# A change to a kernel

A Trainium2 kernel in Tile for eight cores. Each change is traced through the code before it is run; then its result is given, and at the end why.

## The inputs

From the reference program:

~~~python
kernel_name = 'mk_adj_preln_d1_adj_r2_1dba7e'
_drawn_inputs = setup_float32
def setup_float32(seed: int=0):
    np.random.seed(seed)
    _w = jnp.asarray
    def _rec_inputs():
        import jax
        import jax.numpy as jnp
        _gk = jax.random.key(0)
        x = -0.0002928 + 1 * jax.random.normal(jax.random.fold_in(_gk, 1), (4096, 256), jnp.float32)
        _a = jax.random.bernoulli(jax.random.fold_in(_gk, 2), 0.000488281, (4096, 4096))
        _a = jnp.logical_or(_a, jnp.swapaxes(_a, -1, -2))
        _a = jnp.logical_or(_a, jnp.eye(4096, dtype=bool))
        _af = _a.astype(jnp.float32)
        _af = _af * jax.random.uniform(jax.random.fold_in(_gk, 3), (4096, 4096), jnp.float32, 0.05, 1)
        adj = _af
        return (x, adj)
    x, adj = _rec_inputs()
    def _L0_gnn_setup():
        import jax, jax.numpy as jnp
        import numpy as np
        N = 4096
        DIN = 256
        DOUT = 256
        key = jax.random.key(0)
        k1, k2, k3 = jax.random.split(key, 3)
        x = jax.random.normal(k1, (N, DIN), dtype=jnp.float32)
        adj = jax.random.uniform(k2, (N, N), dtype=jnp.float32)
        W = jax.random.normal(k3, (DIN, DOUT), dtype=jnp.float32) * (1.0 / np.sqrt(DIN))
        b = jnp.zeros((DOUT,), dtype=jnp.float32)
        return {'x': x, 'adj': adj, 'W': W, 'b': b}
    _L0_gnn_all = _L0_gnn_setup()
    _L0_gnn_in = {k: v for k, v in _L0_gnn_all.items() if k in ('W', 'b')}
    del _L0_gnn_all
    return {'x': x, 'adj': adj, 'L0_gnn_W': _L0_gnn_in['W'], 'L0_gnn_b': _L0_gnn_in['b']}
def setup_float32(seed=0):
    import zlib
    import numpy as np
    out = dict(_drawn_inputs(seed))
    spreads = {'L0_gnn_b': (0.0, 0.1)}
    factors = {}
    for name, (base, spread) in spreads.items():
        noise = np.random.default_rng([zlib.crc32(name.encode()), seed]).standard_normal(out[name].shape)
        drawn = base * np.exp(spread * noise) if base else spread * noise
        out[name] = jnp.asarray(drawn.astype(out[name].dtype))
    for name, factor in factors.items():
        out[name] = (out[name] * factor).astype(out[name].dtype)
    return out
def setup_inputs():
    return {k: jnp.asarray(v).astype(jnp.bfloat16) for k, v in setup_float32(0).items()}
~~~

## The kernel

This version passes the check below.

~~~python
import numpy as np
import concourse.bass as bass
import concourse.tile as tile
from concourse import mybir
from concourse.libnrt import (
    PhysicalAddress,
    get_dma_mask_from_physical,
    logical_to_physical_core_id,
)
N, D, P = 4096, 256, 128
BF = mybir.dt.bfloat16
F32 = mybir.dt.float32
AF = mybir.ActivationFunctionType
OP = mybir.AluOpType
ET = mybir.EngineType
TINY = 1.3e-35
QMIN = 3.7e-18
def input_shard_spec():
    return {"adj": (("core_b", "hbm", "core_a"), None)}
def kernel(tc, ins, outs):
    nc = tc.nc
    x, adj, W, b = ins["x"], ins["adj"], ins["L0_gnn_W"], ins["L0_gnn_b"]
    out = outs[0]
    cst = np.zeros((P, 292), np.float32)
    cst[:, :128] = np.eye(P)
    cst[:, 128:160] = np.tile(np.eye(32), (4, 1))
    cst[:, 160:164] = np.repeat(np.eye(4), 32, axis=0)
    cst[:4, 164:292] = np.repeat(np.eye(4), 32, axis=1)
    const_d = nc.inline_tensor(cst.astype(mybir.dt.np(BF)), name="const_tab")
    with (
        tc.sbuf_pool(name="const", bufs=1) as cp,
        tc.sbuf_pool(name="big", bufs=1) as bp,
        tc.sbuf_pool(name="work", bufs=2) as wp,
        tc.psum_pool(name="acc", bufs=1) as ap_,
        tc.psum_pool(name="ps", bufs=1) as pp,
        tc.psum_pool(name="small", bufs=1) as sp_,
    ):
        a_nat = [bp.tile([P, 4, 1024], BF, name=f"a_nat{s}") for s in range(4)]
        a_t = [bp.tile([P, 16, P, 2], BF, name=f"a_t{s}") for s in range(4)]
        x_own = bp.tile([P, 4, D], BF, name="x_own")
        x_res = bp.tile([P, 4, D], BF, name="x_res")
        hr = bp.tile([P, 4, D], BF, name="hr")
        ht = bp.tile([P, 8, P], BF, name="ht")
        p_own = [bp.tile([P, D], BF, name=f"p_own{s}") for s in range(4)]
        p_all = [bp.tile([P, 8, D], BF, name=f"p_all{s}") for s in range(4)]
        pg = [bp.tile([P, 8, D], BF, name=f"pg{s}") for s in range(4)]
        rs_all = [bp.tile([4, 8, 32], F32, name=f"rs_all{s}") for s in range(4)]
        gath = [bp.tile([P, 8, D], BF, name=f"gath{s}") for s in range(4)]
        o_sb = [bp.tile([P, D], BF, name=f"o_sb{s}") for s in range(4)]
        parts = [cp.tile([P, 4], F32, name=f"part{s}") for s in range(4)]
        part_b = cp.tile([P, 4], F32, name="part_b")
        d_all = [cp.tile([P, 8], F32, name=f"d_all{s}") for s in range(4)]
        d_own = cp.tile([P, 4], F32, name="d_own")
        bank = [ap_.tile([P, 512], F32, name=f"acc{s}") for s in range(4)]
        acc = [t[:, :D] for t in bank]
        col_ps = sp_.tile([P, 512], F32, name="col_ps")
        row_bank = sp_.tile([P, 128], F32, name="row_bank")
        row_ps = [row_bank[0:4, 32 * s : 32 * s + 32] for s in range(4)]
        pw3 = sp_.tile([P, 512], F32, name="pw3")
        oc = pw3[:, 256:260]
        cbf = cp.tile([P, 292], BF, name="cbf")
        cf = cp.tile([P, 164], F32, name="cf")
        ident = cbf[:, 0:128]
        fold = cf[:, 0:32]
        blk_t = cf[:, 32:36]
        blk = cf[0:4, 36:164]
        fold4 = cp.tile([P, 4, P], BF, name="fold4")
        rsc = cp.tile([P, 4], F32, name="rsc")
        q_own = [cp.tile([4, 32], F32, name=f"q{s}") for s in range(4)]
        w_sb = cp.tile([P, 2, D], BF, name="w_sb")
        b_bc = cp.tile([P, D], BF, name="b_bc")
        ones_c = cp.tile([4, 1], F32, name="ones_c")
        eps = cp.tile([P, 1], F32, name="eps")
        st = cp.tile([P, 4, 6], F32, name="st")
        mv = cp.tile([P, 4, 2], F32, name="mv")
        std = cp.tile([P, 4], F32, name="std")
        rstd = cp.tile([P, 4], F32, name="rstd")
        steps, by = [], {}
        def step(name, eng, dur, deps, prio, fn, at=0.0, lat=0.0):
            by[name] = dict(name=name, eng=eng, dur=dur, deps=list(deps), prio=prio, fn=fn, at=at, lat=lat)
            steps.append(by[name])
        def order():
            free, left, out_ = {}, list(steps), []
            done = {}
            while left:
                best = None
                for o in left:
                    if any(d not in done for d in o["deps"]):
                        continue
                    r = o["at"]
                    for d in o["deps"]:
                        p = by[d]
                        r = max(r, done[d] + p["lat"] + (0.06 if p["eng"] == o["eng"] else 0.16))
                    t = max(r, free.get(o["eng"], 0.0))
                    k = (t, o["prio"])
                    if best is None or k < best[0]:
                        best = (k, o, t)
                (_, _), o, t = best
                out_.append((t, o))
                left.remove(o)
                done[o["name"]] = t + o["dur"]
                free[o["eng"]] = t + o["dur"]
            out_.sort(key=lambda to: to[0])
            return [o for _, o in out_]
        LOAD_AT = (11.8, 14.0, 14.8, 15.6, 16.4, 17.2, 18.45, 20.65, 21.45, 23.7, 24.5, 25.3, 27.5, 28.3, 29.1, 30.0)
        v, sc_, g, pe = nc.vector, nc.scalar, nc.gpsimd, nc.tensor
        a_rows = adj[:, :].rearrange("(m ii s) (q c) -> s m q ii c", m=4, ii=32, s=4, q=4)
        loads = []
        def sync_dep(inst, on, why):
            tc.add_manual_dep(
                inst.ins, on.ins.name,
                mybir.DependencyInfo(mybir.DependencyClass.Sync, mybir.DependencyReason.DATA),
                reason=why,
            )
        def load(eng, s, m):
            ld = eng.dma_start(out=a_nat[s][:, m, :], in_=a_rows[s, m])
            deep = 3 if 5 < len(loads) < 13 else 4
            if len(loads) >= deep:
                sync_dep(ld, loads[-deep], "keep the DMA queues short for the exchanges")
            loads.append(ld)
        def tr(s, m):
            dst = a_t[s][:, :, :, :].rearrange("p t r e -> p t (r e)").bitcast(F32)
            v.transpose(
                dst[:, :, 32 * m : 32 * m + 32].rearrange("p (r c) i -> p r c i", r=8),
                a_nat[s][:, m, :].bitcast(F32).rearrange("p (r i c) -> p r c i", r=8, i=32, c=2),
            )
        first = [0] * 4
        def unit(s, sc, js):
            c, e = divmod(sc, 2)
            for r in js:
                first[s] += 1
                pe.matmul(
                    acc[s], a_t[s][:, 2 * r + c, :, e], pg[sc][:, r, :],
                    start=(first[s] == 1), stop=(first[s] == 32),
                )
        RS = ("AAAA", "TTAA", "TTAA", "AAAH")
        def rs_pe(s, m):
            ms_ = [i for i in range(4) if RS[s][i] == "T"]
            for k in range(2):
                pe.matmul(
                    bank[3][:], fold4[:, m, :], a_nat[s][:, m, 512 * k : 512 * k + 512],
                    start=(m == ms_[0] and k == 0), stop=(m == ms_[-1] and k == 1),
                )
        def rs_act(s, m, lo, hi):
            junk = wp.tile([P, 1024], BF, name="junk", tag="junk")
            sc_.activation(
                junk[:, : hi - lo], a_nat[s][:, m, lo:hi], AF.Copy, accum_out=parts[s][:, m : m + 1]
            )
        def rs_red(s):
            junk = wp.tile([P, 512], BF, name="junk3", tag="junk3")
            sc_.activation(junk[:], bank[3][:], AF.Copy, accum_out=rsc[:, s : s + 1])
        fcs = [cp.tile([P, 32], F32, name=f"fc{s}") for s in range(4)]
        ms = [cp.tile([4, 32], F32, name=f"m{s}") for s in range(4)]
        rcs = [cp.tile([P, 8], F32, name=f"rc{s}") for s in range(4)]
        rco = cp.tile([P, 4], F32, name="rco")
        mos = [cp.tile([4, 4, 32], F32, name=f"mo{s}") for s in range(4)]
        def row_mm(s):
            ops = [(parts[s][:], fold)]
            if "T" in RS[s]:
                ops.append((blk_t, fcs[s][:]))
            if "H" in RS[s]:
                ops.append((part_b[:], fold))
            for k, (lhs, rhs) in enumerate(ops):
                pe.matmul(row_ps[s], lhs, rhs, start=k == 0, stop=k == len(ops) - 1)
        def send(k, dst, src):
            inc = cc.remote_dma_broadcast_einops(
                dst[:], src, remote_sem=cc.sems[k], repeat="R p f -> S p R f"
            )
            cc.wait_inc(cc.sems[k], inc, acquire=[dst[:]])
        def d_tr(s):
            for hh in range(2):
                vw = rs_all[s][:, 4 * hh : 4 * hh + 4, :].rearrange("p q j -> p (q j)")
                pe.transpose(col_ps[:, 8 * s + 4 * hh : 8 * s + 4 * hh + 4], vw, fold[0:4, 0:4])
        def msk(dst, src, rc):
            v.scalar_tensor_tensor(out=dst, in0=src, scalar=QMIN, in1=rc, op0=OP.is_gt, op1=OP.mult)
        def scale(e, s, r):
            src, dst, sca = p_all[s][:, r, :], pg[s][:, r, :], d_all[s][:, r : r + 1]
            if e == "A":
                sc_.activation(dst, src, AF.Copy, scale=sca)
            elif e == "P":
                g.tensor_scalar(out=dst, in0=src, scalar1=sca, scalar2=1.0, op0=OP.mult, op1=OP.mult)
            else:
                v.tensor_scalar(out=dst, in0=src, scalar1=sca, scalar2=None, op0=OP.mult)
        ht_ps = pp.tile([P, 8, P], BF, name="ht_ps")
        pws = {}
        def ln(s):
            v.tensor_scalar(
                out=hr[:, s, :], in0=x_own[:, s, :], scalar1=mv[:, s, 0:1], scalar2=0.0,
                op0=OP.subtract, op1=OP.max,
            )
        def h_tr(s):
            for c in range(2):
                pe.transpose(ht_ps[:, 2 * s + c, :], hr[:, s, 128 * c : 128 * c + 128], ident)
        def p_mm(s):
            pws[s] = (bank[s] if s < 3 else pw3)[:, :D]
            for c in range(2):
                pe.matmul(pws[s], ht[:, 2 * s + c, :], w_sb[:, c, :], start=(c == 0), stop=(c == 1))
        def fold_build():
            v.tensor_copy(cf[:], cbf[:, 128:292])
            for m in range(4):
                v.tensor_copy(fold4[:, m, 32 * m : 32 * m + 32], cbf[:, 128:160])
        X_AT, MM = 12.7, 0.24
        step("fold4", "D", 0.5, [], 0, fold_build, at=11.8)
        for s in range(4):
            gq = s // 2
            step(f"st{s}", "D", 0.335, ["fold4"], 1, lambda s=s: v.bn_stats(out=st[:, s, :], in_=x_own[:, s, :]), at=X_AT)
            step(f"ag{s}", "D", 0.075, [f"st{s}"], 0.9, lambda s=s: v.bn_aggr(out=mv[:, s, :], in_=st[:, s, :]))
            step(f"hr{s}", "D", 0.2, [f"ag{s}"], 0.8, lambda s=s: ln(s))
            step(f"htr{s}", "T", 0.22, [f"hr{s}"], 1, lambda s=s: h_tr(s))
            step(f"pmm{s}", "T", 2 * MM, [f"ht{gq}"], 1 if s < 2 else 14, lambda s=s: p_mm(s), at=13.6)
            step(
                f"pev{s}", "A", 0.36, [f"pmm{s}", f"rstd{gq}"], 1 if s < 2 else 14,
                lambda s=s: sc_.activation(
                    p_own[s][:], pws[s], AF.Copy, scale=rstd[:, s : s + 1]
                ),
            )
            step(
                f"psend{s}", "P", 0.05, [f"pev{s}"] + ([f"rsend{s - 1}"] if s else []), 1,
                lambda s=s: send(s, p_all[s], p_own[s][:]),
            )
            step(f"pdma{s}", f"P{s}", 0.0, [f"psend{s}"], 5, None, lat=3.2)
        for gq in range(2):
            sl = slice(2 * gq, 2 * gq + 2)
            dp = [f"ag{2 * gq}", f"ag{2 * gq + 1}"]
            step(f"std{gq}", "A", 0.2, dp, 0.5, lambda sl=sl: sc_.activation(std[:, sl], mv[:, sl, 1], AF.Sqrt, bias=eps[:]))
            step(f"rstd{gq}", "D", 0.09, [f"std{gq}"], 0.7, lambda sl=sl: v.reciprocal(rstd[:, sl], std[:, sl]))
            step(
                f"ht{gq}", "D", 0.33, [f"htr{2 * gq}", f"htr{2 * gq + 1}"], 0.6,
                lambda gq=gq: v.tensor_copy(ht[:, 4 * gq : 4 * gq + 4, :], ht_ps[:, 4 * gq : 4 * gq + 4, :]),
            )
        for k in range(26):
            step(
                f"warm{k}", "T", 0.2, ["fold4"], 99,
                lambda: pe.matmul(col_ps[:, 256:512], ident, fold4[:, 0:2, :].rearrange("p m i -> p (m i)"), start=True, stop=True),
                at=12.6 + 0.2 * k,
            )
        for n in range(16):
            s, m = divmod(n, 4)
            step(f"ld{n}", f"L{n}", 0.0, [], 6, None, at=LOAD_AT[n])
            step(f"tr{s}{m}", "D", 0.6, [f"ld{n}"], 20 + s, lambda s=s, m=m: tr(s, m))
            kind = RS[s][m]
            if kind == "T":
                prev = [f"rs{s}{m - 1}"] if m else [f"red{s - 1}"] if s and "T" in RS[s - 1] else []
                step(f"rs{s}{m}", "T", 0.53, [f"ld{n}", "fold4"] + prev, 10 + s, lambda s=s, m=m: rs_pe(s, m))
            elif kind == "A":
                step(f"rs{s}{m}", "A", 1.04, [f"ld{n}"], 10 + s, lambda s=s, m=m: rs_act(s, m, 0, 1024))
            else:
                step(f"rs{s}{m}", "A", 0.62, [f"ld{n}"], 10, lambda s=s, m=m: rs_act(s, m, 0, 512))
                step(
                    f"rs{s}{m}b", "D", 0.6, [f"ld{n}"], 5,
                    lambda s=s, m=m: v.tensor_reduce(
                        out=part_b[:, m : m + 1], in_=a_nat[s][:, m, 512:], op=OP.add, axis=mybir.AxisListType.X
                    ),
                )
        plans = ("DDDPDDDP", "DDDPDDPD", "DDDPDDPD", "DDDADDAP")
        cost = {"D": 0.2, "A": 0.4, "P": 0.45}
        for s in range(4):
            rs = [o for o in (f"rs{s}{m}{b_}" for m in range(4) for b_ in ("", "b")) if o in by and RS[s][int(o[3])] != "T"]
            if "T" in RS[s]:
                step(
                    f"red{s}", "A", 0.58, [f"rs{s}{m}" for m in range(4) if RS[s][m] == "T"], 2,
                    lambda s=s: rs_red(s),
                )
                step(
                    f"fc{s}", "A", 0.2, [f"red{s}"], 2,
                    lambda s=s: sc_.activation(fcs[s][:], fold, AF.Copy, scale=rsc[:, s : s + 1]),
                )
                rs.append(f"fc{s}")
            step(f"row{s}", "T", 0.1, rs, 2, lambda s=s: row_mm(s))
            step(
                f"mx{s}", "D", 0.1, [f"row{s}"], 2,
                lambda s=s: v.tensor_scalar(out=ms[s][:], in0=row_ps[s], scalar1=TINY, scalar2=None, op0=OP.max),
            )
            step(f"q{s}", "A", 0.12, [f"mx{s}"], 2, lambda s=s: sc_.activation(q_own[s][:], ms[s][:], AF.Sqrt))
            step(f"rsend{s}", "P", 0.05, [f"q{s}"], 0, lambda s=s: send(4 + s, rs_all[s], q_own[s][:]))
            step(f"rdma{s}", f"R{s}", 0.0, [f"rsend{s}"], 0, None, lat=1.6 if s < 3 else 0.7)
            step(f"dtr{s}", "T", 0.15, [f"rdma{s}"], 2, lambda s=s: d_tr(s))
            step(f"rc{s}", "D", 0.12, [f"dtr{s}"], 2, lambda s=s: v.reciprocal(rcs[s][:], col_ps[:, 8 * s : 8 * s + 8]))
            step(f"d{s}", "D", 0.08, [f"rc{s}"], 2, lambda s=s: msk(d_all[s][:], col_ps[:, 8 * s : 8 * s + 8], rcs[s][:]))
            for r in range(8):
                e = plans[s][r]
                step(
                    f"sc{s}{r}", e, cost[e], [f"d{s}", f"pdma{s}"], 8 + s + r / 10,
                    lambda e=e, s=s, r=r: scale(e, s, r),
                )
            step(
                f"mo{s}", "P", 0.41, [f"q{s}", f"psend{min(s + 1, 3)}"], 30,
                lambda s=s: g.tensor_tensor(
                    mos[s][:], blk.rearrange("p (m i) -> p m i", m=4),
                    q_own[s][:].unsqueeze(1).broadcast_to([4, 4, 32]), op=OP.mult,
                ),
            )
            step(
                f"oc{s}", "T", 0.1, [f"mo{s}"], 30,
                lambda s=s: pe.matmul(
                    oc[:, s : s + 1], mos[s][:].rearrange("p m i -> p (m i)"), ones_c[:], start=True, stop=True
                ),
            )
            for sc in range(4):
                for hf in range(2):
                    js = range(4 * hf, 4 * hf + 4)
                    dp = [f"tr{s}{m}" for m in range(4)] + [f"sc{sc}{r}" for r in js]
                    if s == 3:
                        dp.append("red2")
                    step(f"u{s}{sc}{hf}", "T", 4 * 0.131, dp, 40 + 4 * s + sc, lambda s=s, sc=sc, js=js: unit(s, sc, js))
        step("rco", "D", 0.09, [f"oc{s}" for s in range(4)], 30, lambda: v.reciprocal(rco[:], oc))
        step("down", "D", 0.08, ["rco"], 30, lambda: msk(d_own[:], oc, rco[:]))
        t1s = [cp.tile([P, D], F32, name=f"t1_{s}") for s in range(4)]
        for s in range(4):
            step(
                f"ep{s}", "D", 0.4, [f"u{s}{sc}{hf}" for sc in range(4) for hf in range(2)] + ["down"], 3,
                lambda s=s: v.scalar_tensor_tensor(
                    out=t1s[s][:], in0=acc[s], scalar=d_own[:, s : s + 1], in1=b_bc[:], op0=OP.mult, op1=OP.add
                ),
            )
            step(
                f"eq{s}", "D", 0.34, [f"ep{s}"], 3,
                lambda s=s: v.scalar_tensor_tensor(
                    out=o_sb[s][:], in0=t1s[s][:], scalar=0.0, in1=x_res[:, s, :], op0=OP.max, op1=OP.add
                ),
            )
        with (
            tc.collective(
                replica_groups=[list(range(8))],
                shared_outs=[*[t[:] for t in p_all], *[t[:] for t in rs_all], *[t[:] for t in gath]],
                sems=12,
            ) as cc,
            tc.manual_schedule(engines={ET.PE, ET.DVE, ET.Activation, ET.SP, ET.Pool}),
        ):
            pid = nc.sync.partition_id()
            load(nc.scalar, 0, 0)
            nc.scalar.dma_start(out=cbf[:], in_=const_d[:, :])
            nc.scalar.preload_act_table(AF.Sqrt)
            nc.gpsimd.dma_start(out=w_sb[:], in_=W[:, :].rearrange("(c p) d -> p c d", p=P))
            xq = x[:, :].rearrange("(q u) d -> q u d", q=4)[:, bass.ds(pid * P, P), :]
            nc.sync.dma_start(
                out=x_own[:].rearrange("p s d -> p (s d)"),
                in_=xq.rearrange("q (i s) d -> q i (s d)", s=4),
            )
            for n in range(1, 16):
                load(nc.sync, *divmod(n, 4))
            xr = nc.sync.dma_start(
                out=x_res[:],
                in_=x[bass.ds((pid & 3) * 1024 + (pid & 4) * 128, 512), :].rearrange("(u s) d -> u s d", s=4),
            )
            sync_dep(xr, loads[-1], "after the shard")
            nc.sync.dma_start(out=b_bc[:], in_=b[:].rearrange("(o d) -> o d", o=1).broadcast_to([P, D]))
            v.memset(fold4[:], 0.0)
            v.memset(ones_c[:], 1.0)
            v.memset(eps[:], 1e-5)
            v.memset(part_b[:], 0.0)
            for s in range(4):
                v.memset(parts[s][:], 0.0)
            for o in order():
                if o["fn"] is not None:
                    o["fn"]()
            ov = out[:, :].rearrange("(r u s) d -> s u r d", r=8, s=4, u=P)
            for arm in tc.SwitchCoreId([ET.Pool, ET.SP]):
                lg = arm.logical
                rank, base = lg % 8, lg - lg % 8
                blk_i = 2 * (rank % 4) + rank // 4
                root = logical_to_physical_core_id(base, arm.node_id_4, trn_type="TRN2")
                mask = get_dma_mask_from_physical(arm.pa.phys, root)
                pa = PhysicalAddress.from_phys(root)
                for s in range(4) if rank else ():
                    cc.remote_dma(
                        gath[s][:, blk_i, :], o_sb[s][:], remote_sem=cc.sems[8 + s],
                        pid=pa.pnc, routing_id=pa.rid, dma_engine_mask=mask,
                    )
                if rank == 0:
                    tot = sum(
                        get_dma_mask_from_physical(
                            logical_to_physical_core_id(base + k, arm.node_id_4, trn_type="TRN2"), root
                        ).bit_count()
                        for k in range(1, 8)
                    )
                    for s in range(4):
                        nc.sync.dma_start(out=ov[s, :, 0, :], in_=o_sb[s][:])
                        cc.wait_inc(cc.sems[8 + s], tot, acquire=[gath[s][:, 1:, :]])
                        nc.sync.dma_start(out=ov[s, :, 1:, :], in_=gath[s][:, 1:, :])
~~~

## The check

Each version is built for the chip and then run in the instruction-level simulator with its race detector on. The run must end, and the outputs must be finite and agree with the reference within bounds. A version can fail by a data race, a semaphore race, a deadlock, NaN or inf, wrong values, a read of memory that it has not written, or a refusal by the build. The simulator fills memory that was never written with NaN and refuses most reads of bytes that still belong to an earlier tile. Tile gives a tile its slot at its first write; tiles of one tag take their slots in the order in which the code first writes them, while other ready work may be reordered; a deadlock over slots is found when the kernel is built.

## Change 1, to the kernel above

~~~diff
--- before.py
+++ after.py
@@ -1,3 +1,4 @@
+import re
 import numpy as np
 import concourse.bass as bass
 import concourse.tile as tile
@@ -79,30 +80,63 @@
         def step(name, eng, dur, deps, prio, fn, at=0.0, lat=0.0):
             by[name] = dict(name=name, eng=eng, dur=dur, deps=list(deps), prio=prio, fn=fn, at=at, lat=lat)
             steps.append(by[name])
+        def urgency(n):
+            if n == "fold4":
+                return 0
+            k = re.match(r"[a-z0]*[a-z]", n).group(0)
+            s = int(n[len(k)]) if n[len(k) :] else 0
+            if k in ("st", "ag", "hr", "htr", "pmm", "pev", "psend", "pdma"):
+                if k in ("psend", "pdma") or (k in ("pmm", "pev") and s == 1):
+                    return (1, 5, 9, 12)[s]
+                return 1 if s < 2 else 5
+            if k in ("std", "rstd", "ht"):
+                return 1 if s == 0 else 5
+            c = (2, 6, 9, 12)
+            if k in ("ld", "rs", "red", "fc", "row", "mx", "q", "rsend", "rdma", "dtr", "rc", "d"):
+                return c[s] if k != "ld" else 0
+            if k == "tr":
+                return c[s] + 1
+            if k == "sc":
+                return c[s] + 2
+            if k in ("xres", "mo", "oc", "rco0", "down0"):
+                return 14.5
+            if k == "u":
+                sc = int(n[2])
+                top = max(s, sc)
+                if top < 3:
+                    return c[top] + (2.4 if s == top else 2.5)
+                return 15 + 0.1 * s + (0.3 if s == 3 and sc < 3 else 0.4 if s == 3 else 0)
+            return 16 if k in ("ep", "eq") else 99
         def order():
-            free, left, out_ = {}, list(steps), []
-            done = {}
-            while left:
-                best = None
-                for o in left:
-                    if any(d not in done for d in o["deps"]):
-                        continue
-                    r = o["at"]
-                    for d in o["deps"]:
-                        p = by[d]
-                        r = max(r, done[d] + p["lat"] + (0.06 if p["eng"] == o["eng"] else 0.16))
-                    t = max(r, free.get(o["eng"], 0.0))
-                    k = (t, o["prio"])
-                    if best is None or k < best[0]:
-                        best = (k, o, t)
-                (_, _), o, t = best
-                out_.append((t, o))
-                left.remove(o)
+            busy, done, out_ = {}, {}, []
+            for o in steps:
+                o["prio"] = urgency(o["name"])
+            rank_of = {n: k for k, n in enumerate(by)}
+            todo = sorted(steps, key=lambda o: (o["prio"], rank_of[o["name"]]))
+            def place(o):
+                if o["name"] in done:
+                    return
+                r = o["at"]
+                for d in o["deps"]:
+                    p = by[d]
+                    place(p)
+                    gap = 0.13 if p["eng"] == o["eng"] else 0.2 if p["eng"] == "T" else 0.15
+                    if p["eng"] == o["eng"] and p["eng"] in "TP":
+                        gap = 0.0
+                    r = max(r, done[d] + p["lat"] + gap)
+                t = r
+                for lo, hi in sorted(busy.setdefault(o["eng"], [])):
+                    if t + o["dur"] <= lo:
+                        break
+                    t = max(t, hi)
+                busy[o["eng"]].append((t, t + o["dur"]))
                 done[o["name"]] = t + o["dur"]
-                free[o["eng"]] = t + o["dur"]
-            out_.sort(key=lambda to: to[0])
-            return [o for _, o in out_]
-        LOAD_AT = (11.8, 14.0, 14.8, 15.6, 16.4, 17.2, 18.45, 20.65, 21.45, 23.7, 24.5, 25.3, 27.5, 28.3, 29.1, 30.0)
+                out_.append((t, len(out_), o))
+            for o in todo:
+                place(o)
+            out_.sort(key=lambda to: to[:2])
+            return [o for _, _, o in out_]
+        LOAD_AT = (11.8, 14.0, 14.8, 15.6, 16.4, 17.2, 18.5, 20.7, 21.5, 22.3, 24.4, 25.2, 26.1, 27.8, 29.0, 29.9)
         v, sc_, g, pe = nc.vector, nc.scalar, nc.gpsimd, nc.tensor
         a_rows = adj[:, :].rearrange("(m ii s) (q c) -> s m q ii c", m=4, ii=32, s=4, q=4)
         loads = []
@@ -114,7 +148,7 @@
             )
         def load(eng, s, m):
             ld = eng.dma_start(out=a_nat[s][:, m, :], in_=a_rows[s, m])
-            deep = 3 if 5 < len(loads) < 13 else 4
+            deep = 3 if len(loads) > 5 else 4
             if len(loads) >= deep:
                 sync_dep(ld, loads[-deep], "keep the DMA queues short for the exchanges")
             loads.append(ld)
@@ -125,6 +159,7 @@
                 a_nat[s][:, m, :].bitcast(F32).rearrange("p (r i c) -> p r c i", r=8, i=32, c=2),
             )
         first = [0] * 4
+        q_inst, pids = {}, {}
         def unit(s, sc, js):
             c, e = divmod(sc, 2)
             for r in js:
@@ -152,7 +187,7 @@
         fcs = [cp.tile([P, 32], F32, name=f"fc{s}") for s in range(4)]
         ms = [cp.tile([4, 32], F32, name=f"m{s}") for s in range(4)]
         rcs = [cp.tile([P, 8], F32, name=f"rc{s}") for s in range(4)]
-        rco = cp.tile([P, 4], F32, name="rco")
+        rco = cp.tile([P, 4], F32, name="rco0")
         mos = [cp.tile([4, 4, 32], F32, name=f"mo{s}") for s in range(4)]
         def row_mm(s):
             ops = [(parts[s][:], fold)]
@@ -271,9 +306,9 @@
                 f"mx{s}", "D", 0.1, [f"row{s}"], 2,
                 lambda s=s: v.tensor_scalar(out=ms[s][:], in0=row_ps[s], scalar1=TINY, scalar2=None, op0=OP.max),
             )
-            step(f"q{s}", "A", 0.12, [f"mx{s}"], 2, lambda s=s: sc_.activation(q_own[s][:], ms[s][:], AF.Sqrt))
+            step(f"q{s}", "A", 0.12, [f"mx{s}"], 2, lambda s=s: q_inst.__setitem__(s, sc_.activation(q_own[s][:], ms[s][:], AF.Sqrt)))
             step(f"rsend{s}", "P", 0.05, [f"q{s}"], 0, lambda s=s: send(4 + s, rs_all[s], q_own[s][:]))
-            step(f"rdma{s}", f"R{s}", 0.0, [f"rsend{s}"], 0, None, lat=1.6 if s < 3 else 0.7)
+            step(f"rdma{s}", f"R{s}", 0.0, [f"rsend{s}"], 0, None, lat=1.3 if s < 3 else 0.95)
             step(f"dtr{s}", "T", 0.15, [f"rdma{s}"], 2, lambda s=s: d_tr(s))
             step(f"rc{s}", "D", 0.12, [f"dtr{s}"], 2, lambda s=s: v.reciprocal(rcs[s][:], col_ps[:, 8 * s : 8 * s + 8]))
             step(f"d{s}", "D", 0.08, [f"rc{s}"], 2, lambda s=s: msk(d_all[s][:], col_ps[:, 8 * s : 8 * s + 8], rcs[s][:]))
@@ -291,7 +326,7 @@
                 ),
             )
             step(
-                f"oc{s}", "T", 0.1, [f"mo{s}"], 30,
+                f"oc{s}", "T", 0.1, [f"mo{s}", "pev3"], 30,
                 lambda s=s: pe.matmul(
                     oc[:, s : s + 1], mos[s][:].rearrange("p m i -> p (m i)"), ones_c[:], start=True, stop=True
                 ),
@@ -300,15 +335,22 @@
                 for hf in range(2):
                     js = range(4 * hf, 4 * hf + 4)
                     dp = [f"tr{s}{m}" for m in range(4)] + [f"sc{sc}{r}" for r in js]
-                    if s == 3:
-                        dp.append("red2")
+                    dp.append("red2" if s == 3 else f"pev{s}")
                     step(f"u{s}{sc}{hf}", "T", 4 * 0.131, dp, 40 + 4 * s + sc, lambda s=s, sc=sc, js=js: unit(s, sc, js))
-        step("rco", "D", 0.09, [f"oc{s}" for s in range(4)], 30, lambda: v.reciprocal(rco[:], oc))
-        step("down", "D", 0.08, ["rco"], 30, lambda: msk(d_own[:], oc, rco[:]))
+        step("rco0", "D", 0.09, [f"oc{s}" for s in range(4)], 30, lambda: v.reciprocal(rco[:], oc))
+        step("down0", "D", 0.08, ["rco0"], 30, lambda: msk(d_own[:], oc, rco[:]))
+        def x_load():
+            xr = nc.sync.dma_start(
+                out=x_res[:],
+                in_=x[bass.ds((pids[0] & 3) * 1024 + (pids[0] & 4) * 128, 512), :].rearrange("(u s) d -> u s d", s=4),
+            )
+            sync_dep(xr, q_inst[3], "after the last exchange of row sums")
+            nc.sync.dma_start(out=b_bc[:], in_=b[:].rearrange("(o d) -> o d", o=1).broadcast_to([P, D]))
+        step("xres0", "S", 0.5, ["q3"], 13, x_load)
         t1s = [cp.tile([P, D], F32, name=f"t1_{s}") for s in range(4)]
         for s in range(4):
             step(
-                f"ep{s}", "D", 0.4, [f"u{s}{sc}{hf}" for sc in range(4) for hf in range(2)] + ["down"], 3,
+                f"ep{s}", "D", 0.4, [f"u{s}{sc}{hf}" for sc in range(4) for hf in range(2)] + ["down0", "xres0"], 3,
                 lambda s=s: v.scalar_tensor_tensor(
                     out=t1s[s][:], in0=acc[s], scalar=d_own[:, s : s + 1], in1=b_bc[:], op0=OP.mult, op1=OP.add
                 ),
@@ -327,7 +369,7 @@
             ) as cc,
             tc.manual_schedule(engines={ET.PE, ET.DVE, ET.Activation, ET.SP, ET.Pool}),
         ):
-            pid = nc.sync.partition_id()
+            pid = pids[0] = nc.sync.partition_id()
             load(nc.scalar, 0, 0)
             nc.scalar.dma_start(out=cbf[:], in_=const_d[:, :])
             nc.scalar.preload_act_table(AF.Sqrt)
@@ -339,12 +381,6 @@
             )
             for n in range(1, 16):
                 load(nc.sync, *divmod(n, 4))
-            xr = nc.sync.dma_start(
-                out=x_res[:],
-                in_=x[bass.ds((pid & 3) * 1024 + (pid & 4) * 128, 512), :].rearrange("(u s) d -> u s d", s=4),
-            )
-            sync_dep(xr, loads[-1], "after the shard")
-            nc.sync.dma_start(out=b_bc[:], in_=b[:].rearrange("(o d) -> o d", o=1).broadcast_to([P, D]))
             v.memset(fold4[:], 0.0)
             v.memset(ones_c[:], 1.0)
             v.memset(eps[:], 1e-5)
~~~

### Trace

1. The diff, in order.
   - Adds `import re` and `urgency(n)`, which turns a step name into a priority.
   - Rewrites `order()` as a recursive `place` that fills holes in `busy` lists, then sorts by time.
   - Changes the `LOAD_AT` numbers, and the load depth becomes 3 from the seventh load on.
   - Adds the dicts `q_inst` and `pids`. The tile `rco` gets the name `rco0`.
   - `q{s}` stores its activation instruction. The `rdma` latencies change.
   - `oc{s}` also depends on `pev3` (bank `pw3`).
   - `u{s}..` depends on `pev{s}` for s<3, and still on `red2` for s=3 (the `bank` tiles).
   - Steps `rco0` and `down0` are renamed. The `x_res` and `b_bc` loads move into step `xres0`, behind `q3`; `ep{s}` depends on `down0` and `xres0`.

2. Does `urgency` raise on any name? `re.match(r"[a-z0]*[a-z]", n)` must end on a letter. "u000" gives "u", with s=0 and sc=`int(n[2])`=0. "rs33b" stops at the 3 and gives "rs", s=3. "ld9" gives s=9, but `c[s] if k != "ld" else 0` does not evaluate `c[9]`. "warm25" gives s=2 and 99. "sc00" gives "sc". "std1" gives 5. "psend3" gives 12. No index leaves its tuple.

3. "rco0" backtracks to "rco" and "down0" to "down", while the list tests "rco0" and "down0". Both therefore get 99 rather than 14.5. Is that harmful? `ep0` has priority 16 and calls `place(p)` on each dependency, so `rco0` and then `down0` are placed before it. Only the estimated time is affected.

4. Can `place` recurse for ever? The new edges are u0..u2 to pev, oc to pev3, ep to xres0 and xres0 to q3. pev3 leads to pmm3, ht1, htr, hr, ag, st, fold4. q3 leads to mx3, row3 and the rs3 steps, then loads. rs20 leads to red1, rs11, rs10. psend3 leads to rsend2 and q2. None reaches u, oc or ep, so the graph has no cycle. Every dependency name exists: `down0`, `xres0`, `pev0..3`, `red2`.

5. Does the sorted list keep producers in front? A consumer starts at `done[d] + lat + gap` or later, with gap 0 only where both are on T or both on P. Steps on those have positive durations (0.05 for psend), so the start is strictly later. The zero-length ones, `ld` and `pdma`/`rdma`, sit on unique engine names and add 0.15. The hole search stops at `t + dur <= lo`, or moves to `hi`, and never goes below r. The order is topological over the declared edges.

6. That leaves undeclared edges, where a read could be issued before its write. `rs0*` of kind A does not list fold4, yet `row0` reads `fold` from `cf`. fold4 has priority 0 and is placed first on D at 11.8, ending at 12.3; row0 follows ld3 at 15.6. `mo` reads `blk` after q, later still. `pws[s]` is set in pmm and pev depends on pmm. `sc{s}{r}` lists both `d{s}` and `pdma{s}`, covering `d_all` and `p_all`. `u` lists the four `tr{s}m` and its own four `sc`. The memsets of `parts`, `eps` and `ones_c` are issued before the loop. Nothing is read early.

7. PSUM, `bank[0..2]`: `p_mm(s)` writes `bank[s][:, :D]`, the same columns as `acc[s]`. Could a unit be issued between pmm and pev, destroying p? The line `dp.append("red2" if s == 3 else f"pev{s}")` closes it. Units run 4×2×4 = 32 matmuls; `first[s]` is counted at issue, so the first has start and the 32nd has stop, whichever u is placed first. The first start overwrites the old p values.

8. `bank[3]`: rs10 and rs11 form one group (start at m=0,k=0, stop at m=1,k=1), then red1. rs20 depends on red1, rs21 on rs20, and red2 on both. u3 waits for red2. `p_mm(3)` goes to `pw3`, so dropping pev3 there loses nothing.

9. `pw3`: pmm3 uses columns 0..255 and oc columns 256..259 of one bank. The Trainium skill's PSUM page says that a start matmul clears the written bits of its whole bank, so an oc between the two pmm3 matmuls would break the sum. Both matmuls are in one step, and now `pev3` precedes oc. The four oc matmuls are each single; clearing bits leaves their neighbours' data. `row_bank` is alike: each `row_mm` group is issued whole.

10. `col_ps`: warm matmuls write columns 256..511, dtr transposes 0..31. Holes may place a warm between a dtr and its `rc`. Columns are disjoint, start clears no data, and PE against DVE access of one bank is ordered by Tile. K=4 and K=128 share row group 0, so they are not separate row tiles.

11. `x_load`: is `q_inst[3]` filled? xres0 lists q3 and starts at least 0.15 later, so the lambda with `__setitem__` has run. `pids[0]` is assigned before the loop. `sync_dep` reads `.ins` of an activation result, the same handle form as a DMA's. The removed wait on `loads[-1]` guarded queue length only; `x_res` is a separate bufs=1 tile. Its readers are eq behind ep, and `b_bc`'s reader is ep; ep lists xres0. Both writes precede their reads.

12. Deadlock? SP issues all its shard loads first, then xr waiting for q3. By its listed dependencies q3 needs only loads, ACT, PE and DVE work, all earlier in the one global order. The deeper load waits point backwards (`loads[-3]`). Pool may wait in place after a send, but every core has the same order and each send precedes its own wait, so by induction all advance. `junk` has two slots, and each of its tiles is used by one ACT instruction. No cycle appears.

13. Semaphores: psend uses 0..3, rsend 4..7, the final gather 8..11, each once with its own wait. psend{s} still follows rsend{s-1}. Reordering sends mixes no counts. How `wait_inc` is lowered is not printed.

14. Weighing: no certain fault was found. The mis-keyed rco/down priorities cost at most time. The riskiest new access is the moved `x_res`/`b_bc` load, closed by `"xres0"` in ep's dependencies; next is reuse of `bank[s]` by units under the new order, closed by `pev{s}`. The forecast is that the version passes.

Verdict before the run: it passes the check (chance of passing: 88 in 100).

### Result

The version passed the check.

## Why change 1 passed

A near version read memory that it had not written, or went out of bounds:

~~~text
concourse.bass_interp.WorkerFailure: Worker process crashed during simulation: 1 (exit code 1), 2 (exit code 1), 3 (exit code 1), 4 (exit code 1), 5 (exit code 1), 6 (exit code 1), 7 (exit code 1), 8 (exit code 1)
Worker 1 raised RuntimeError: Attempt to read data for sbuf tensor b_bc_174 (id: 61) accessed memory that's uninitialized
(The other workers' errors are in this exception's `raised`, and on stderr.)
~~~

From that version to this one (the hunks that bear on the fault; 3 others are left out):

~~~diff
--- before.py
+++ after.py
@@ -340,8 +340,16 @@
         step("rco0", "D", 0.09, [f"oc{s}" for s in range(4)], 30, lambda: v.reciprocal(rco[:], oc))
         step("down0", "D", 0.08, ["rco0"], 30, lambda: msk(d_own[:], oc, rco[:]))
+        def x_load():
+            xr = nc.sync.dma_start(
+                out=x_res[:],
+                in_=x[bass.ds((pids[0] & 3) * 1024 + (pids[0] & 4) * 128, 512), :].rearrange("(u s) d -> u s d", s=4),
+            )
+            sync_dep(xr, q_inst[3], "after the last exchange of row sums")
+            nc.sync.dma_start(out=b_bc[:], in_=b[:].rearrange("(o d) -> o d", o=1).broadcast_to([P, D]))
+        step("xres0", "S", 0.5, ["q3"], 13, x_load)
         t1s = [cp.tile([P, D], F32, name=f"t1_{s}") for s in range(4)]
         for s in range(4):
             step(
-                f"ep{s}", "D", 0.4, [f"u{s}{sc}{hf}" for sc in range(4) for hf in range(2)] + ["down0"], 3,
+                f"ep{s}", "D", 0.4, [f"u{s}{sc}{hf}" for sc in range(4) for hf in range(2)] + ["down0", "xres0"], 3,
                 lambda s=s: v.scalar_tensor_tensor(
                     out=t1s[s][:], in0=acc[s], scalar=d_own[:, s : s + 1], in1=b_bc[:], op0=OP.mult, op1=OP.add
@@ -383,10 +391,4 @@
                 if o["fn"] is not None:
                     o["fn"]()
-            xr = nc.sync.dma_start(
-                out=x_res[:],
-                in_=x[bass.ds((pid & 3) * 1024 + (pid & 4) * 128, 512), :].rearrange("(u s) d -> u s d", s=4),
-            )
-            sync_dep(xr, q_inst[3], "after the last exchange of row sums")
-            nc.sync.dma_start(out=b_bc[:], in_=b[:].rearrange("(o d) -> o d", o=1).broadcast_to([P, D]))
             ov = out[:, :].rearrange("(r u s) d -> s u r d", r=8, s=4, u=P)
             for arm in tc.SwitchCoreId([ET.Pool, ET.SP]):
~~~

The easiest break is the moved load. Tile records a dependency from its access history, so a read traced before any write of those bytes has no write to wait for. `ep{s}` reads `b_bc[:]` inside the `order()` loop, and `eq{s}` reads `x_res[:, s, :]`. The near version left both `nc.sync.dma_start` calls after that loop, where `q_inst[3]` already existed, so every `ep` was traced before `b_bc` was first written. The run reports exactly that: `sbuf tensor b_bc_174`, "uninitialized". `x_res` had the same defect; `eq` follows `ep`, so `b_bc` is met first, and its own fault was not run.

Here the loads form `x_load`, run as `step("xres0", "S", 0.5, ["q3"], 13, x_load)`, and `ep{s}` ends its dependencies with `["down0", "xres0"]`. `place` puts dependencies first and the sort keeps them ahead, so both DMAs are traced before `ep` and, through it, `eq`. `["q3"]` also makes `q_inst[3]` exist before `sync_dep` uses it. In the kernel before the change the loads stood ahead of the loop, which gave the same protection.

The rule comes from the code and Tile's tracking; the message confirms it.

On a chip. No chip run of this version is shown, and a pass in the simulator leaves that open.

The trace in hindsight. The forecast was right. Step 11 decided it, with step 5 on ordering.

Step 12 is false in "Pool may wait in place after a send": `cc.wait_inc` without `block_collective=True` executes nothing and holds no engine; later accesses of the `acquire` buffers wait. Step 12 also says "The deeper load waits": the limit drops from 4 to 3 for the last three loads, so they are shallower.

Step 8 is false in "dropping pev3 there": the old units had no `pev` dependency, only `red2` for s = 3, so nothing was dropped.

Step 13 left the lowering of `wait_inc` open; by default it only declares a count that will arrive. Step 3's "Only the estimated time is affected" is too narrow, since `order()` sorts the issue order by that time; the dependencies still keep the order correct. The pass supports steps 7 and 9 in the simulator only.

To carry over. When a load is moved behind a value that a scheduled loop creates, check that it is still traced before every reader: make it a step and list it in the readers' dependencies, for each buffer it fills.
